# A change to a kernel

A Trainium2 kernel in raw Bass. Each change is traced through the code before it is run; then its result is given, and at the end why.

## The inputs

From the reference program:

~~~python
kernel_name = 'mk_conv_attn_hybrid_d2_conv_nchw512_r2_86bd14'
~~~

The reference program's inputs, by name, type and shape:

~~~text
x: float32 [4, 256, 32, 32]
L0_conv_norm_gamma: float32 [256]
L0_conv_norm_beta: float32 [256]
L0_conv_wq: float32 [256, 256]
L0_conv_bq: float32 [256]
L0_conv_wk: float32 [256, 256]
L0_conv_bk: float32 [256]
L0_conv_wv: float32 [256, 256]
L0_conv_bv: float32 [256]
L0_conv_wp: float32 [256, 256]
L0_conv_bp: float32 [256]
L1_attn_q_w: float32 [256, 256]
L1_attn_k_w: float32 [256, 256]
L1_attn_v_w: float32 [256, 256]
L1_attn_o_w: float32 [256, 256]
L1_attn_gate_w: float32 [512, 256]
L1_attn_up_w: float32 [512, 256]
L1_attn_down_w: float32 [256, 512]
L1_attn_norm1_w: float32 [256]
L1_attn_norm2_w: float32 [256]
L1_ffn_gate_w: float32 [8, 256]
L1_ffn_w1: float32 [8, 1024, 256]
L1_ffn_b1: float32 [8, 1024]
L1_ffn_w2: float32 [8, 256, 1024]
L1_ffn_b2: float32 [8, 256]
~~~

## The kernel

This version passes the check below. Parts that the changes do not touch are left out, as marked.

~~~python
from contextlib import ExitStack
import concourse.bass as bass
from concourse import mybir
F32 = mybir.dt.float32
F32R = mybir.dt.float32r
F16 = mybir.dt.float16
U32 = mybir.dt.uint32
ALU = mybir.AluOpType
ACT = mybir.ActivationFunctionType
AX = mybir.AxisListType
P = 128
B = 4
C = 256
T = 1024
CC = C // P
# ... lines 16 to 21 left out
class Scope:
# ... lines 23 to 29 left out
    def sem(self, name):
        sem = self.ctx.enter_context(self.nc.semaphore(f"{self.tag}_{name}"))
# ... lines 32 to 62 left out
def prepare_weights(nc, tag, units, ident, fold, further=()):
    with ExitStack() as ctx:
        s = Scope(nc, ctx, tag)
        value, (out_hi, out_lo), (dst_hi, dst_lo), value_bias, out_bias, fold_bias, fold_bias_loaded = fold
# ... lines 67 to 75 left out
        turned = [s.ps(f"turned{i}", [P, 512]) for i in range(3)]
# ... lines 77 to 82 left out
        with nc.Block() as block:
# ... lines 84 to 94 left out
            def _(pe):
                for n, (u, k) in enumerate(strips):
# ... lines 97 to 101 left out
                    for o in range(w.shape[0] // P):
                        last = pe.transpose(turned[n % 3][:, o * P:(o + 1) * P], view(u)[:, o, k * P:(k + 1) * P], ident[:, :])
                    last.then_inc(turned_full, 1)
                    if k == w.shape[1] // P - 1:
                        pe.wait_ge(turned_full, n + 1)
                        pe.sem_inc(unit_read, 1)
# ... lines 108 to 119 left out
            def _(act):
                for n, (u, k) in enumerate(strips):
# ... lines 122 to 126 left out
                    act.activation(hi[:, k, :], turned[n % 3][:, 0:w.shape[0]], ACT.Copy, scale=CW_GAIN).then_inc(hi_done, 1)
# ... lines 128 to 132 left out
            def _(dve):
                for n, (u, k) in enumerate(strips):
# ... lines 135 to 139 left out
                    dve.scalar_tensor_tensor(lo[:, k, :], turned[n % 3][:, 0:w.shape[0]], CW_GAIN, hi[:, k, :],
# ... lines 141 to 257 left out
def conv_attention(nc, xs, x1, scale, shift, norm, w, bias, bias_loaded, fold_bias, ident, token_weights, token_parts, pieces, last_rows):
    SCALE = float(C) ** -0.5 / CW_GAIN ** 2
    UNITS, LAG = 12, 3
    SLOTS = 4
    STEPS = B * QB
    HALF = QB // 2
    with ExitStack() as ctx:
# ... lines 265 to 285 left out
        turned = [s.sem(f"turned{i}") for i in range(SLOTS)]
# ... lines 287 to 290 left out
        whole = dict(token_weights)
# ... lines 292 to 305 left out
        with nc.Block() as block:
            @block.sync
            def _(sp):
# ... lines 309 to 325 left out
                for n in range(STEPS):
# ... lines 327 to 330 left out
                    sp.dma_start_transpose(pt_hi[q][:, :, :], ph_hi[q][:, :]).then_inc(turned[q], 16)
                    sp.wait_ge(ph_lo_done, n + 1)
                    sp.dma_start_transpose(pt_lo[q][:, :, :], ph_lo[q][:, :]).then_inc(turned[q], 16)
# ... lines 334 to 346 left out
            def _(pe):
# ... lines 348 to 380 left out
                def weighted(n):
# ... lines 382 to 393 left out
                    pe.wait_ge(turned[q], 32 * (n // SLOTS + 1))
# ... lines 395 to 414 left out
            def _(act):
# ... lines 416 to 436 left out
                def exps(b, i):
# ... lines 438 to 444 left out
                    if n >= SLOTS:
                        act.wait_ge(turned[n % SLOTS], 32 * (n // SLOTS))
# ... lines 447 to 577 left out
D = C
H = 8
HD = D // H
# ... lines 581 to 583 left out
PAIRS = NT // 2
# ... lines 585 to 591 left out
def token_block(nc, x1, t2, ident, ident_h, w, t1, mixed, norm1_w, norm2_w, pieces, weight_turns, carried, gate_loads):
# ... lines 593 to 602 left out
    with ExitStack() as ctx:
# ... lines 604 to 611 left out
        stack = s.sb("stack", [P, 2, 2, 2, H, 4, HD], F16)
        qkT = s.sb("qkT", [P, 2, H, T], F16)
# ... lines 614 to 631 left out
        names = ("half_inv", "half_attn", "half_hi", "half_lo", "consts", "x_loaded0", "x_loaded1", "x_loaded2", "x_loaded3", "norm_loaded", "stats_done", "front_scal", "front_act", "late_scal", "late_act", "res_done", "u_done", "h_done",
                 "hsq_done", "h_full", "hT_hi", "hT_lo", "qkv_full", "qk_copied", "v_copied", "gsq_done", "fac_done",
                 "scaled", "squared", "summed", "stack_hi", "stack_dup", "stack_lo", "stack_x", "turned0", "turned1",
                 "score_full", "exp_done", "av_step", "inv_done", "attn_done", "aT_hi", "aT_lo",
                 "o_full", "x2_done", "x2sq_done", "h2_done", "h2_full", "h2T_hi", "h2T_lo", "gate_full", "silu_done", "ffprod_done",
                 "ff_hi_done", "ff_lo_done", "down_full", "o_added", "t2_done", "t2_stored", "part_turned0", "part_turned1", "part_kept0", "part_kept1", "log_done", "alpha_done", "row_stats", "row_mv_done", "row_var_done", "row_root_done", "passed")
        S = {n: s.sem(n) for n in names}
# ... lines 639 to 649 left out
        with nc.Block() as block:
            @block.gpsimd
            def _(pool):
# ... lines 653 to 655 left out
                for slot in range(2):
                    pool.memset(stack[:, slot, :, :, :, 3, :], 0.0).then_inc(S["consts"], 1)
                pool.wait_ge(S["consts"], 5)
                pool.affine_select(out=later[:, :], in_=later[:, :], compare_op=ALU.is_ge, fill=-BARRIER, base=0,
                                   pattern=[[1, P]], channel_multiplier=-1).then_inc(S["consts"], 1)
                pool.affine_select(out=barrier[:, :], in_=barrier[:, :], compare_op=ALU.not_equal, fill=BARRIER, base=0,
                                   pattern=[[-1, P]], channel_multiplier=1).then_inc(S["consts"], 1)
                for slot in range(2):
                    pool.memset(stack[:, slot, 0, :, :, 3, 2:4], 1.0).then_inc(S["consts"], 1)
                    pool.memset(stack[:, slot, 1, :, :, 3, 0:2], 1.0).then_inc(S["consts"], 1)
                def second_high(b):
                    for pr in range(PAIRS):
                        pool.wait_ge(S["stack_hi"], b * 3 * PAIRS + (3 * pr + 1))
                        pool.sem_inc(S["passed"], 1)
                        st = stack[:, pr % 2, 0, :, :, :, :]
                        pool.tensor_copy(st[:, :, :, 2, :], st[:, :, :, 0, :]).then_inc(S["stack_dup"], 1)
                pieces.load(pool, EARLY)
                pieces.load(pool, EARLY + 1)
                late_ends = (EARLY, EARLY + 5, EARLY + 10, *(len(pieces.splits) for _ in range(2)))
                for b in range(B):
                    second_high(b)
                    pieces.run(pool, late_ends[b], late_ends[b + 1], len(pieces.splits))
                pieces.stored(pool, len(pieces.splits))
            CONSTS = 11
            @block.sync
            def _(sp):
                def load(b, pr):
                    sp.wait_ge(S["res_done"], b * PAIRS)
                    sp.dma_start(t1[:, 2 * pr:2 * pr + 2, :], x1.rearrange("b (n t p) d -> b n p t d", p=P, t=2)[b, pr]).then_inc(S[f"x_loaded{pr}"], 16)
                def store(b, prs):
                    for pr in prs:
                        sp.wait_ge(S["t2_done"], b * PAIRS + (pr + 1))
                        sp.dma_start(t2.rearrange("(b n t p) d -> b n p t d", p=P, t=2, n=PAIRS)[b, pr],
                                     res[:, 2 * pr:2 * pr + 2, :]).then_inc(last_stored if isinstance(b, int) and b == B - 1 else S["t2_stored"], 16)
                def turn(b, pr):
                    sp.wait_ge(S["stack_x"], b * PAIRS + (pr + 1))
                    sp.wait_ge(S["stack_dup"], b * PAIRS + (pr + 1))
                    if pr == 0 and (not isinstance(b, int) or b > 0):
                        sp.wait_ge(S["score_full"], b * 2 * NS)
                    sp.sem_inc(S["passed"], 1)
                    for t in (2 * pr, 2 * pr + 1):
                        for side in range(2):
                            sp.dma_start_transpose(qkT[:, side, :, t * P:(t + 1) * P],
                                                   stack[:, pr % 2, side, t % 2, :, :, :].rearrange("p h g d -> p (h g d)")).then_inc(S[f"turned{pr % 2}"], 16)
                def turn_part(n):
                    q, (src, k, _) = n % 2, weight_turns[n]
                    sp.wait_ge(S[f"part_kept{q}"], 16 * (n // 2))
                    sp.dma_start_transpose(part_buf[q].rearrange("p (k r) -> p k r", k=k), src).then_inc(S[f"part_turned{q}"], 16)
                def keep_part(n):
                    q = n % 2
                    sp.wait_ge(S[f"part_turned{q}"], 16 * (n // 2 + 1))
                    sp.dma_start(weight_turns[n][2], part_buf[q]).then_inc(S[f"part_kept{q}"], 16)
                def turn_parts(b, first, last):
                    if first == 0:
                        for q in range(2):
                            sp.wait_ge(pieces.parts_stored[q], 16 * TURNS_PER_BATCH * (b + 1))
                        sp.wait_ge(S["stack_lo"], (b + 1) * 2 * PAIRS)
                        turn_part(TURNS_PER_BATCH * b)
                    for n in range(TURNS_PER_BATCH * b + first, TURNS_PER_BATCH * b + last):
                        if n + 1 < TURNS_PER_BATCH * (b + 1):
                            turn_part(n + 1)
                        keep_part(n)
                for pr in range(PAIRS):
                    load(0, pr)
                for dst, src in ((n1, norm1_w), (n2, norm2_w)):
                    sp.dma_start(dst[:, :], src.rearrange("(a d) -> a d", a=1).to_broadcast((P, D))).then_inc(S["norm_loaded"], 16)
                for dst, src, sem in gate_loads:
                    sp.dma_start(dst, src, allow_slow_non_contiguous=True).then_inc(sem, 16)
                for pr in range(PAIRS):
                    turn(0, pr)
                turn_parts(0, 0, 2)
                for b in range(1, B):
                    for pr in range(PAIRS):
                        load(b, pr)
                    turn_parts(b - 1, 2, TURNS_PER_BATCH)
                    store(b - 1, (0, 1))
                    turn(b, 0)
                    turn(b, 1)
                    turn(b, 2)
                    store(b - 1, (2,))
                    turn(b, 3)
                    store(b - 1, (3,))
                    turn_parts(b, 0, 2)
                turn_parts(B - 1, 2, TURNS_PER_BATCH)
                store(B - 1, range(PAIRS))
                sp.wait_ge(S["t2_stored"], 16 * PAIRS * (B - 1))
            @block.tensor
            def _(pe):
                def h_turned(b, pr):
                    pe.wait_ge(S["h_done"], b * NT + (2 * pr + 2))
                    for c in range(CC):
                        for t in range(2):
                            last = pe.transpose(bank[:, h_bank(b, pr), (c * 2 + t) * P:(c * 2 + t + 1) * P],
                                                h[:, 2 * pr + t, c * P:(c + 1) * P], ident[:, :])
                    last.then_inc(S["h_full"], 1)
                def qkv(b, t):
                    wh, wl = w["qkv"]
                    pe.wait_ge(S["hT_lo"], b * PAIRS + (t // 2 + 1))
                    pe.wait_ge(S["qk_copied"], b * NT + t)
                    if t == 0:
                        pe.wait_ge(S["attn_done"], b * NR)
# ... lines 757 to 765 left out
                def attention(b, nb):
                    for slot in range(2):
                        pe.wait_ge(S[f"turned{slot}"], b * 128 + 64)
# ... lines 769 to 772 left out
                    def scores(m):
# ... lines 774 to 776 left out
                        if (r, kb) == (2, 0):
                            for slot in range(2):
                                pe.wait_ge(S[f"turned{slot}"], b * 128 + 128)
                        for p in range(2):
# ... lines 781 to 783 left out
                            for i in range(2):
                                hh = 4 * hg + 2 * p + i
                                last = pe.matmul(bank[:, 2 * (n % 2) + i, q0:512], qkT[:, 1, hh, kb * P:(kb + 1) * P],
                                                 qkT[:, 0, hh, qh * 512 + q0:(qh + 1) * 512], start=True, stop=not diagonal[m])
# ... lines 788 to 942 left out
            def _(act):
# ... lines 944 to 946 left out
                def lengths(b, ts):
                    for t in ts:
                        act.wait_ge(S["h_done"], b * NT + (t + 1))
                        act.wait_ge(S["hsq_done"], b * NT + t)
                        act.activation(junk[:, :], h[:, t, :], ACT.Square, accum_out=hsq[:, t:t + 1]).then_inc(S["hsq_done"], 1)
                def length_roots(b):
                    act.wait_ge(S["hsq_done"], (b + 1) * NT)
                    act.activation(ta[:, 0:NT], hsq[:, :], ACT.Sqrt, scale=0.25).then_inc(S["front_act"], 1)
                def h_high(b, pr):
                    act.wait_ge(S["h_full"], b * PAIRS + (pr + 1))
                    act.wait_ge(S["qkv_full"], b * 2 * NT + 4 * max(pr - 1, 0))
                    act.activation(hT[pr % 2][0][:, :, :], bank[:, h_bank(b, pr), :].rearrange("p (c q) -> p c q", c=CC), ACT.Copy, scale=X_GAIN).then_inc(S["hT_hi"], 1)
                def logs(b):
                    act.wait_ge(S["front_scal"], b * FRONT_DVE + 11)
                    act.activation(ta[:, 0:NT], tc[:, 0:NT], ACT.Ln).then_inc(S["front_act"], 1)
                    act.activation(tb[:, 0:NT], td[:, 0:NT], ACT.Ln).then_inc(S["front_act"], 1)
                def qk_copy(b, t):
                    act.wait_ge(S["qkv_full"], b * 2 * NT + (2 * t + 1))
                    act.activation(qk[:, t, :, :], bank[:, 6, :], ACT.Copy, scale=UNGAIN).then_inc(S["qk_copied"], 1)
                    act.wait_ge(S["qk_copied"], b * NT + (t + 1))
                    for side in range(2):
                        act.wait_ge(S["gsq_done"], b * 2 * NT + (2 * t + side))
                        act.activation(junk_qk[:, :], qk[:, t, side, :], ACT.Square,
                                       accum_out=gsq[:, t, side:side + 1]).then_inc(S["gsq_done"], 1)
                def qk_roots(b):
                    act.wait_ge(S["gsq_done"], (b + 1) * 2 * NT)
                    act.wait_ge(S["alpha_done"], b + 1)
                    act.activation(ta[:, :], gsq[:, :, :], ACT.Sqrt).then_inc(S["front_act"], 1)
                def tanhs(b):
                    act.wait_ge(S["front_scal"], b * FRONT_DVE + 16)
                    act.activation(tc[:, :], tb[:, :], ACT.Tanh).then_inc(S["front_act"], 1)
                def stack_high(b, pr):
                    act.wait_ge(S["scaled"], b * PAIRS + (pr + 1))
                    if pr >= 2 or not isinstance(b, int) or b > 0:
                        act.wait_ge(S[f"turned{pr % 2}"], b * 128 + pr // 2 * 64)
                    act.wait_ge(S["summed"], b * PAIRS + max(pr - 1, 0))
                    act.activation(squares[pr], qk[:, 2 * pr:2 * pr + 2, :, :].rearrange("p a b c -> p (a b c)"),
                                   ACT.Square).then_inc(S["squared"], 1)
                    act.activation(stack[:, pr % 2, 0, :, :, 0, :],
                                   qk[:, 2 * pr:2 * pr + 2, 0, :].rearrange("p t (h d) -> p t h d", h=H), ACT.Copy).then_inc(S["stack_hi"], 1)
                    for t in range(2):
                        act.activation(stack[:, pr % 2, 1, t, :, 0:2, :],
                                       qk[:, 2 * pr + t, 1, :].rearrange("p (h g d) -> p h g d", h=H, g=1).to_broadcast((P, H, 2, HD)),
                                       ACT.Copy).then_inc(S["stack_hi"], 1)
                def attention(b, nb):
                    for m in range(NS):
                        q0 = first_query(m)
                        act.wait_ge(S["av_step"], b * NS + max(m - 1, 0))
                        for p in range(2):
                            n = 2 * m + p
                            act.wait_ge(S["score_full"], b * 2 * NS + n + 1)
                            src = bank[:, 2 * (n % 2):2 * (n % 2) + 2, q0:512]
                            act.activation(probs[:, m % 2, 2 * p:2 * p + 2, q0:512], src, ACT.Exp, scale=SCALE).then_inc(S["exp_done"], 1)
                        if steps[m][1] == 2 and steps[m][0] > 0:
                            aT(b, steps[m][0] - 1)
                        if m in (O_STEP + 3, O_STEP + 4):
                            late_squares(b, m - O_STEP - 3)
                        if m == ROOT_STEP:
                            late_roots(b, 0)
                            if nb is not None:
                                norm_roots(nb)
                        if m == ROOT_STEP + 3:
# ... lines 1009 to 1028 left out
                    if n >= 2:
                        act.wait_ge(S["ffprod_done"], b * 2 * FC + (n - 1))
                    act.activation(probs[:, 0, n % 2, :], bank[:, 2 * (n % 2), :], ACT.Silu, scale=UNGAIN).then_inc(S["silu_done"], 1)
                def ff_high(b, n):
                    act.wait_ge(S["ffprod_done"], b * 2 * FC + (n + 1))
                    act.wait_ge(S["down_full"], b * PAIRS + n // FC * 2)
                    act.activation(ff_hi[:, n % FC, :], probs[:, 1, n % 2, :], ACT.Copy, scale=X_GAIN * UNGAIN).then_inc(S["ff_hi_done"], 1)
                def last_aT(b):
                    hg, qh = rounds[NR - 1]
                    for half, (attn_sem, hi_sem) in enumerate((("half_attn", "half_hi"), ("attn_done", "aT_hi"))):
                        act.wait_ge(S[attn_sem], b + 1 if half == 0 else b * NR + NR)
                        ts = slice(qh * 512 + half * 256, qh * 512 + (half + 1) * 256)
                        act.activation(turned_hi[:, hg, ts], attn_buf(NR - 1)[:, half * 256:(half + 1) * 256], ACT.Copy, scale=X_GAIN).then_inc(S[hi_sem], 1)
                def aT(b, r):
                    hg, qh = rounds[r]
                    act.wait_ge(S["attn_done"], b * NR + r + 1)
                    act.activation(turned_hi[:, hg, qh * 512:(qh + 1) * 512], attn_buf(r), ACT.Copy, scale=X_GAIN).then_inc(S["aT_hi"], 1)
                def first_front():
                    norm_roots(0)
                    h_high(0, 0)
                    h_high(0, 1)
                    lengths(0, range(NT))
                    length_roots(0)
                    logs(0)
                    for pr in range(PAIRS):
                        qk_copy(0, 2 * pr)
                        qk_copy(0, 2 * pr + 1)
                        if pr + 2 < PAIRS:
                            h_high(0, pr + 2)
                    qk_roots(0)
                    tanhs(0)
                    act.wait_ge(S["consts"], CONSTS)
                    for pr in range(PAIRS):
                        stack_high(0, pr)
                def late(b, nb):
                    silu(b, 0)
                    last_aT(b)
                    h_high(nb, 1)
                    silu(b, 1)
                    lengths(nb, range(0, 4))
                    qk_copy(nb, 0)
                    late_squares(b, 2)
                    late_squares(b, 3)
                    ff_high(b, 0)
                    qk_copy(nb, 1)
                    h_high(nb, 2)
                    late_roots(b, 1)
                    ff_high(b, 1)
                    qk_copy(nb, 2)
                    lengths(nb, range(4, NT))
                    length_roots(nb)
                    qk_copy(nb, 3)
                    silu(b, 2)
                    h2_high(b, 2)
                    h_high(nb, 3)
                    ff_high(b, 2)
                    qk_copy(nb, 4)
                    h2_high(b, 3)
                    logs(nb)
                    for t in range(5, NT):
                        qk_copy(nb, t)
                    qk_roots(nb)
                    silu(b, 3)
                    tanhs(nb)
                    ff_high(b, 3)
                    silu(b, 4)
                    stack_high(nb, 0)
                    ff_high(b, 4)
                    stack_high(nb, 1)
# ... lines 1098 to 1103 left out
                    stack_high(nb, 2)
                    stack_high(nb, 3)
# ... lines 1106 to 1131 left out
            def _(dve):
# ... lines 1133 to 1137 left out
                def statistics(b):
# ... lines 1139 to 1144 left out
                    dve.sem_inc(S["passed"], 1)
# ... lines 1146 to 1231 left out
                def stack_low(b, pr):
# ... lines 1233 to 1236 left out
                    for side in range(2):
                        dve.wait_ge(S["stack_hi"], b * 3 * PAIRS + (3 * pr + 1 + 2 * side))
                        st = stack[:, pr % 2, side, :, :, :, :]
                        src = qk[:, ts, side, :].rearrange("p t (h d) -> p t h d", h=H)
                        dve.tensor_tensor(st[:, :, :, 1 + side, :], src, st[:, :, :, 0, :], ALU.subtract).then_inc(S["stack_lo"], 1)
                    dve.wait_ge(S["summed"], b * PAIRS + (pr + 1))
                    for side in range(2):
                        row = 2 * side
                        x = stack[:, pr % 2, side, :, :, 3, row:row + 2]
                        sq = sq2[:, pr % 2, :, side, :]
# ... lines 1247 to 1249 left out
                    for side in range(2):
                        row = 2 * side
                        x = stack[:, pr % 2, side, :, :, 3, row:row + 2]
                        sq = sq2[:, pr % 2, :, side, :]
                        last = dve.scalar_tensor_tensor(x[:, :, :, 1], sq, -0.5, x[:, :, :, 0], ALU.mult, ALU.subtract)
                        if side == 1:
                            last.then_inc(S["stack_x"], 1)
# ... lines 1257 to 1285 left out
                def row_statistics(b, ts, last):
                    dve.wait_ge(S["t2_done"], b * PAIRS + ts.stop // 2)
                    dve.sem_inc(S["passed"], 1)
# ... lines 1289 to 1291 left out
                    dve.sem_inc(S["passed"], 1)
# ... lines 1293 to 1455 left out
                    second_norm(b, 1)
                    for n in range(2 * FC):
                        if n < 2 * FC - 1:
                            if n == FC:
                                add(b, 0)
                                add(b, 1)
                            ff_product(b, n + 1)
                        ff_low(b, n)
                        if n == 1:
                            h2_low(b, 2)
                        if n == 2:
                            h2_low(b, 3)
                    row_statistics(b, range(NT // 2), False)
                    add(b, 2)
                    row_statistics(b, range(NT // 2, 3 * NT // 4), False)
                    add(b, 3)
                    row_statistics(b, range(3 * NT // 4, NT), True)
                first_front()
                attention(0, 1)
                late(0, 1)
                with dve.Fori(1, B - 1) as b:
                    attention(b, b + 1)
                    late(b, b + 1)
                attention(B - 1, None)
                last_late(B - 1)
                dve.wait_ge(S["t2_done"], B * PAIRS)
E_N = 8
HID = 1024
HC = HID // P
TILES = B * T // P
TOPK = 2
GT = 2
GS = GT * P
PAIRED = TILES * TOPK // GT
SINGLE = E_N - 1
GROUPS = PAIRED + SINGLE
REGION = TILES // GT
ROW = 2 * D + 16
GAIN = 64.0
HID_GAIN = 16.0
TURNS = 4
def route_and_experts(nc, acc, rows, ident, gT, gate_loaded, w1_turned, w2_turned, b1T, b1_loaded, b2, w1T, w2T, w_loaded, expert_of, carried, out):
    PER = TILES // TURNS
    PICKS = PER * TOPK
    COLS = PAIRED * GT + SINGLE
    AHEAD = 3
    ODD = 2 * PAIRED * GS
    row_mv, row_root, last_rows, last_stored = carried
    t2 = acc[0:B * T, :]
    with ExitStack() as ctx:
        s = Scope(nc, ctx, "moe")
        shared = s.sb("shared", [P, 2 * PER * D])
        tok = [shared[:, i * PER * D:(i + 1) * PER * D].rearrange("p (t d) -> p t d", t=PER) for i in range(2)]
        tok += [last_rows, tok[0]]
        hid = last_rows[:, :, :].rearrange("p t d -> p (t d)").rearrange("p (c q) -> p c q", c=HC)
        halves = shared[:, :].bitcast(F16).rearrange("p (n c q) -> p n c q", n=4, c=HC)
        hid_hi, hid_lo = [halves[:, i, :, :] for i in range(2)], [halves[:, 2 + i, :, :] for i in range(2)]
        hot = shared[:, :].bitcast(F16)
        in_col = [hot[:, i * PICKS * P:(i + 1) * PICKS * P].rearrange("p (n q) -> p n q", n=PICKS) for i in range(2)]
        of_col = [hot[:, (2 * P + i * COLS) * PICKS:(2 * P + (i + 1) * COLS) * PICKS].rearrange("p (n q) -> p n q", n=PICKS) for i in range(2)]
        ends = s.sb("ends", [P, 2 * PER * 2 * D], F16)
        xrow = [ends[:, i * PER * 2 * D:(i + 1) * PER * 2 * D].rearrange("p (t r) -> p t r", t=PER) for i in range(2)]
# ... lines 1518 to 1540 left out
        before, all_ones = s.sb("before", [P, P], F16), s.sb("all_ones", [P, P], F16)
# ... lines 1542 to 1546 left out
        token_f = s.sb("token_f", [P, TILES])
        spare, gap = s.sb("spare", [P, COLS + 1]), s.sb("gap", [P, COLS])
        pos, lane, column = (s.sb(n, [P, TILES * TOPK]) for n in ("pos", "lane", "column"))
        lane_h, column_h = (s.sb(n, [P, TILES * TOPK], F16) for n in ("lane_h", "column_h"))
        diff, ratio = s.sb("diff", [P, PER]), s.sb("ratio", [P, PER])
        count = s.sb("count", [P, E_N])
        compared = s.sb("compared", [P, 2 * E_N * REGION])
        cmp = compared[:, :].rearrange("p (e a t) -> p e a t", e=E_N, a=2)
        full_e = s.sb("full_e", [P, E_N, 2])
        scan, mine = s.sb("scan", [P, 2, 2, E_N]), s.sb("mine", [P, 2, E_N])
        base_e, odd_e, above_e, least_e = (s.sb(n, [P, E_N]) for n in ("base_e", "odd_e", "above_e", "least_e"))
        pairs_all, odds_all, until = s.sb("pairs_all", [P, 1]), s.sb("odds_all", [P, 1]), s.sb("until", [P, 2, E_N])
        cmp_g = compared[:, 0:PAIRED * SINGLE].rearrange("p (s e) -> p s e", e=SINGLE)
        cmp_s = s.sb("cmp_s", [P, 2, SINGLE, SINGLE])
        expert_f, either, second = s.sb("expert_f", [P, GROUPS]), s.sb("either", [P, 2, SINGLE]), s.sb("second", [P, SINGLE])
        beyond, odd = s.sb("beyond", [P, TILES * TOPK]), s.sb("odd", [P, TILES * TOPK])
        empty, above = s.sb("empty", [P, COLS]), s.sb("above", [P, COLS])
        slots = s.sb("slots", [P, COLS], U32)
        hbank = s.ps("hbank", [P, HC, GS])
        ybank = [s.ps(f"ybank{i}", [P, GT, D]) for i in range(2)]
        xbank = [s.ps(f"xbank{i}", [P, 512]) for i in range(2)]
        sums, images = (w1T[:, i * (E_N // 2):(i + 1) * (E_N // 2), :, :, :].rearrange("p e a k h -> p (e a k h)").bitcast(F32) for i in range(2))
        sums = sums.rearrange("p (b t d) -> p b t d", b=B, t=T // P)
        images = images.rearrange("p (b c t) -> p b c t", b=B, c=CC)
        out_bank = [hbank[:, 2 * n:2 * n + 2, :].rearrange("p c q -> p (c q)") for n in range(4)]
        out_bank += [x[:, :] for x in xbank] + [x[:, :, :].rearrange("p t d -> p (t d)") for x in ybank]
        lbank, pbank = (hbank[:, c, 0:PER * E_N].rearrange("p (t e) -> p t e", e=E_N) for c in (6, 4))
        cbank, table = hbank[:, 2, 0:E_N], hbank[:, 0, 0:COLS]
        names = ("consts", "narrowed", "tok1", "tok2", "tok3", "xT0", "xT1", "got0", "got1", "got2", "got3",
                 "var_done", "root_done", "rstd_done", "x_done", "x_hi", "x_lo", "x_stored0", "x_stored1", "blank_stored", "extra_stored",
                 "xT_full", "xT_copied", "logit_full", "logit_copied", "top_done", "idx_done", "choice_kept", "oh_done", "member_done",
                 "added_done", "sofar_done", "exp_done", "ratio_done", "weights_set", "placed", "prefix_kept", "counted", "plan", "keyed",
                 "lane_hot", "col_hot", "col_valued", "spread", "slots_known", "which_set", "whither_set", "weighed",
                 "bias_loaded", "h_full", "gelu_done", "hi_done", "lo_done", "y_full", "ysum_done", "y_done", "added", "passed",
                 *(f"sums_loaded{i}" for i in range(2 * B)), "image_full", "image_copied", "image_copied_act", "image_stored")
        S = {n: s.sem(n) for n in names}
        t2_v = t2.rearrange("(a t p) d -> a p t d", p=P, t=PER)
        rows_v = rows.rearrange("(a p) r -> a p r", p=P)
        batch = (B - 1, *range(B - 1))
        CONSTS, NARROWED = 15 + TURNS, 3
        KEYED, WHOLE = 4, 1.5 * 2.0 ** 23
        LOOPS = (PAIRED - 2 * AHEAD) // 4
        def all_tiles(eng, step):
            for j in range(AHEAD):
                step(j, j)
            with eng.Fori(0, LOOPS) as i:
                for r in range(4):
                    step(i * 4 + (AHEAD + r), (AHEAD + r) % 4)
            for j in range(AHEAD + 4 * LOOPS, GROUPS):
                step(j, j % 4)
        def paired(j):
            return not isinstance(j, int) or j < PAIRED
        def columns(j):
            return GT if paired(j) else 1
        def first_column(j):
            return j * GT if paired(j) else PAIRED * GT + (j - PAIRED)
        def arrived(j, r, every):
            if paired(j):
                return (j - r) * (16 * GT // every) + 16 * GT
            return 16 * GT * (PAIRED // every) + 16 * ((j - PAIRED) // every + 1)
        def image_copies(eng, copy, sem, parity):
            for b in range(B):
                for n in range(parity, 2 * CC, 2):
                    eng.wait_ge(S["image_full"], b * 2 * CC + n + 1)
                    copy(images[:, b, n // 2, n % 2 * 512:(n % 2 + 1) * 512], out_bank[b % 2 * 4 + n]).then_inc(sem, 1)
# ... lines 1612 to 1614 left out
        with nc.Block() as block:
            @block.sync
            def _(sp):
                def load_tok(a):
                    sp.dma_start(tok[a][:, :, :], t2_v[batch[a]]).then_inc(S[f"tok{a}"], 16)
                def load_weights(e):
                    sp.dma_start(w1T[:, e, :, :, :].rearrange("p a k h -> p a (k h)"), w1_turned[e]).then_inc(w_loaded, 16)
# ... lines 1622 to 1641 left out
                def step(j, r):
# ... lines 1643 to 1646 left out
                    sp.sem_inc(S["passed"], 1)
# ... lines 1648 to 1663 left out
            def _(pool):
# ... lines 1665 to 1688 left out
                def gather(j, r):
                    n = columns(j)
                    pool.tensor_copy(which[r][:, 0:n], slots[:, bass.ds(first_column(j), n)]).then_inc(S["which_set"], 1)
                    pool.wait_ge(S["which_set"], j + 1)
                    pool.sem_inc(S["passed"], 1)
# ... lines 1694 to 1696 left out
                pool.wait_ge(S["slots_known"], 1)
# ... lines 1698 to 1704 left out
                def step(j, r):
                    n = columns(j)
                    pool.tensor_copy(whither[r][:, 0:n], slots[:, bass.ds(first_column(j), n)]).then_inc(S["whither_set"], 1)
                    if not early(j, 1):
                        q = (r + 1) % 2
                        pool.wait_ge(S[f"xT{q}"], arrived(j - 1, q, 2))
                        pool.wait_ge(S["weighed"], j * 3)
# ... lines 1712 to 1715 left out
                    pool.wait_ge(S["whither_set"], j + 1)
                    pool.wait_ge(S["y_done"], j + 1)
                    pool.sem_inc(S["passed"], 1)
# ... lines 1719 to 1726 left out
            def _(pe):
# ... lines 1728 to 1764 left out
                for a in range(TURNS):
                    pe.wait_ge(S["lane_hot"], a + 1)
                    pe.wait_ge(S["col_valued"], a + 1)
# ... lines 1768 to 1770 left out
                    last.then_inc(S["spread"], 1)
                def expert(j):
                    return pe.value_load(expert_of[0:1, bass.ds(j, 1)], min_val=0, max_val=E_N - 1)
                def up(j, r):
                    q, e = r % 2, expert(j)
                    pe.wait_ge(S[f"xT{q}"], arrived(j, q, 2))
                    own = slice(0, columns(j) * P)
                    for c in range(HC):
                        if c % 2 == 0 and not early(j, 1):
                            pe.wait_ge(S["gelu_done"], j * HC - (HC - 2 - c))
                        n = 0
                        for wp, xp in ((0, 0), (0, 1), (1, 0)):
                            for k in range(CC):
                                last = pe.matmul(hbank[:, c, own], w1T[:, e, wp, k, c * P:(c + 1) * P], rowT[q][:, xp * CC + k, own],
                                                 start=n == 0, stop=n == 5)
                                n += 1
                        if c % 2 == 1:
                            last.then_inc(S["h_full"], 1)
                def down(j, r):
                    q, e = r % 2, expert(j)
                    pe.wait_ge(S["lo_done"], j + 1)
                    if not early(j, 2):
                        pe.wait_ge(S["ysum_done"], j - 1)
                    for t in range(columns(j)):
                        n = 0
                        for c in range(HC):
                            for hp, wp in ((0, 0), (0, 1), (1, 0)):
                                last = pe.matmul(ybank[q][:, t, :], (hid_hi, hid_lo)[hp][q][:, c, t * P:(t + 1) * P], w2T[:, e, wp, c, :],
                                                 start=n == 0, stop=n == 3 * HC - 1)
                                n += 1
                    last.then_inc(S["y_full"], 1)
                def step(j, r):
                    up(j, r)
                    if not early(j, 1):
                        down(j - 1, (r - 1) % 4)
                pe.wait_ge(S["slots_known"], 1)
                pe.wait_ge(w_loaded, 16 * 2 * E_N)
                all_tiles(pe, step)
                down(GROUPS - 1, (GROUPS - 1) % 4)
                for b in range(B):
                    for n in range(2 * CC):
                        c, h = n // 2, n % 2
                        pe.wait_ge(S[f"sums_loaded{2 * b + h}"], 16)
                        if b >= 2:
                            pe.wait_ge((S["image_copied"], S["image_copied_act"])[n % 2], (b - 2) * CC + n // 2 + 1)
                        for i in range(4):
                            last = pe.transpose(out_bank[b % 2 * 4 + n][:, i * P:(i + 1) * P], sums[:, b, h * 4 + i, c * P:(c + 1) * P], ident[:, :])
                        last.then_inc(S["image_full"], 1)
            @block.scalar
            def _(act):
                def store_extra(a):
                    act.wait_ge(S["weights_set"], 3 * (a + 1))
                    act.dma_start(rows_v[batch[a] * PER:(batch[a] + 1) * PER, :, D:ROW // 2].rearrange("t p r -> p t r"),
                                  extra[:, a * PER:(a + 1) * PER, :].bitcast(U32), allow_slow_non_contiguous=True).then_inc(S["extra_stored"], 16)
                def x_high(a, half):
                    ts = slice(half * PER // 2, (half + 1) * PER // 2)
                    act.wait_ge(S["x_done"], a * PER + ts.stop)
                    if a >= 2 and half == 0:
                        act.wait_ge(S[f"x_stored{a % 2}"], 16)
                    act.activation(xrow[a % 2][:, ts, 0:D], tok[a][:, ts, :], ACT.Copy, scale=GAIN).then_inc(S["x_hi"], 1)
                def exps(a):
                    act.wait_ge(S["choice_kept"], 2 * (a + 1))
                    act.wait_ge(S["weights_set"], 3 * a)
                    act.activation(ratio[:, :], diff[:, :], ACT.Exp).then_inc(S["exp_done"], 1)
                act.wait_ge(S["var_done"], 1)
                act.activation(row_root[:, TILES - PER:TILES], last_var[:, :], ACT.Sqrt).then_inc(S["root_done"], 1)
                for a in range(TURNS):
                    for i in range(PER):
                        if a and i == 4:
                            exps(a - 1)
                        act.wait_ge(S["xT_full"], a * PER + i + 1)
                        if a or i > 1:
                            act.wait_ge(S["logit_full"], a * PER + i - 1)
                        act.activation(xT[:, i % 2, :, :], xbank[i % 2][:, 0:CC * P].rearrange("p (c q) -> p c q", c=CC), ACT.Copy).then_inc(S["xT_copied"], 1)
                        if a == 0 and i in (1, 3):
                            x_high(0, i // 2)
                        if a + 1 < TURNS and i in (5, 7):
                            x_high(a + 1, i // 2 - 2)
                    if a:
                        store_extra(a - 1)
                exps(TURNS - 1)
                store_extra(TURNS - 1)
                for a in range(TURNS):
                    act.wait_ge(S["col_hot"], a + 1)
                    for i in range(PER):
                        picks = of_col[a % 2][:, i * TOPK:(i + 1) * TOPK, :]
                        last = act.activation(picks, picks, ACT.Copy, scale=token_f[:, a * PER + i:a * PER + i + 1])
                    last.then_inc(S["col_valued"], 1)
                act.wait_ge(S["slots_known"], 1)
                act.dma_start(b2r, b2.rearrange("(a e) d -> a e d", a=1).to_broadcast((P, E_N, D))).then_inc(S["bias_loaded"], 16)
                act.wait_ge(b1_loaded, 16)
                def step(j, r):
                    e = act.value_load(expert_of[0:1, bass.ds(j, 1)], min_val=0, max_val=E_N - 1)
                    if not early(j, 1):
                        act.wait_ge(S["lo_done"], j)
                    for c in range(HC):
                        act.wait_ge(S["h_full"], j * (HC // 2) + (c // 2 + 1))
                        own = slice(0, columns(j) * P)
                        act.activation(hid[:, c, own], hbank[:, c, own], ACT.Gelu, bias=b1T[:, e, c:c + 1],
                                       scale=1.0 / (GAIN * GAIN)).then_inc(S["gelu_done"], 1)
                all_tiles(act, step)
                image_copies(act, lambda o, i: act.activation(o, i, ACT.Copy), S["image_copied_act"], 1)
            @block.vector
            def _(dve):
                def deviations():
                    dve.tensor_scalar(last_var[:, :], row_mv[:, TILES - PER:TILES, 1], LN_EPS, None, ALU.add).then_inc(S["var_done"], 1)
                    dve.wait_ge(S["root_done"], 1)
                    dve.reciprocal(rstd[:, :], row_root[:, :]).then_inc(S["rstd_done"], 1)
                    dve.wait_ge(S["rstd_done"], 1)
                def normalise(a):
                    if a:
                        dve.wait_ge(S[f"tok{a}"], 16)
                    src = tok[a] if a else last_rows
                    for i in range(PER):
                        t = batch[a] * PER + i
                        dve.tensor_scalar(tok[a][:, i, :], src[:, i, :], row_mv[:, t, 0:1], rstd[:, t:t + 1], ALU.subtract, ALU.mult).then_inc(S["x_done"], 1)
                def low_parts(a):
                    dve.wait_ge(S["x_hi"], 2 * (a + 1))
                    dve.scalar_tensor_tensor(xrow[a % 2][:, :, D:2 * D], tok[a][:, :, :], GAIN, xrow[a % 2][:, :, 0:D], ALU.mult, ALU.subtract).then_inc(S["x_lo"], 1)
# ... lines 1890 to 1916 left out
                def token_weights(a):
                    dve.wait_ge(S["exp_done"], a + 1)
                    dve.tensor_scalar(diff[:, :], ratio[:, :], 1.0, None, ALU.add).then_inc(S["ratio_done"], 1)
# ... lines 1920 to 1922 left out
                    dve.tensor_tensor(fields[a][:, :, 1], ratio[:, :], fields[a][:, :, 0], ALU.mult).then_inc(S["weights_set"], 1)
# ... lines 1924 to 2019 left out
                def one_hots(a):
                    if a >= 2:
                        dve.wait_ge(S["spread"], a - 1)
                    dve.tensor_tensor(of_col[a % 2][:, :, :],
                                      column_h[:, a * PICKS:(a + 1) * PICKS].rearrange("p (n q) -> p n q", q=1).to_broadcast((P, PICKS, COLS)),
                                      col_no[:, :].rearrange("p (n q) -> p n q", n=1).to_broadcast((P, PICKS, COLS)), ALU.is_equal).then_inc(S["col_hot"], 1)
                    dve.tensor_tensor(in_col[a % 2][:, :, :],
                                      lane_h[:, a * PICKS:(a + 1) * PICKS].rearrange("p (n q) -> p n q", q=1).to_broadcast((P, PICKS, P)),
                                      lane_no[:, :].rearrange("p (n q) -> p n q", n=1).to_broadcast((P, PICKS, P)), ALU.is_equal).then_inc(S["lane_hot"], 1)
                def slot_tokens(n):
                    dve.wait_ge(S["spread"], TURNS)
# ... lines 2031 to 2035 left out
                    dve.tensor_tensor(slots[:, 0:COLS], table, empty[:, :], ALU.add).then_inc(S["slots_known"], 1)
# ... lines 2037 to 2058 left out
                def weigh(j, r):
# ... lines 2060 to 2062 left out
                    dve.scalar_tensor_tensor(first_w[:, 0:n], got_fields[r][:, 0:n, 2], e, got_fields[r][:, 0:n, 0], ALU.is_equal, ALU.mult).then_inc(S["weighed"], 1)
                    dve.scalar_tensor_tensor(second_w[:, 0:n], got_fields[r][:, 0:n, 2], e, got_fields[r][:, 0:n, 1], ALU.not_equal, ALU.mult).then_inc(S["weighed"], 1)
                    dve.wait_ge(S["weighed"], j * 3 + 2)
                    dve.tensor_tensor(pick_w[r][:, 0:n], first_w[:, 0:n], second_w[:, 0:n], ALU.add).then_inc(S["weighed"], 1)
# ... lines 2067 to 2073 left out
                def out(j, r):
# ... lines 2075 to 2080 left out
                    dve.scalar_tensor_tensor(y[q][:, 0:n, :], ybank[q][:, 0:n, :], 1.0 / (GAIN * HID_GAIN),
                                             b2r[:, bass.ds(e, 1), :].to_broadcast((P, n, D)), ALU.mult, ALU.add).then_inc(S["ysum_done"], 1)
                    dve.wait_ge(S["ysum_done"], j + 1)
                    dve.wait_ge(S["weighed"], j * 3 + 3)
# ... lines 2085 to 2097 left out
def build(nc, x, p, out):
    x1 = nc.dram_tensor("x1_scratch", (B, T, C), F32).ap()
    acc = nc.dram_tensor("acc_scratch", (B * T + GT * P, D), F32).ap()
    rows = nc.dram_tensor("rows_scratch", (B * T + GT * P, ROW // 2), U32).ap()
# ... lines 2102 to 2105 left out
    weight_turns = [(parts[part, e], k, turned[e, :, part, :]) for parts, k, turned in ((w1_parts, CC, w1_turned), (w2_parts, HC, w2_turned))
# ... lines 2107 to 2111 left out
    with ExitStack() as whole:
# ... lines 2113 to 2127 left out
        at, parts = 0, {}
# ... lines 2129 to 2160 left out
        with ExitStack() as ctx:
            s = Scope(nc, ctx, "l2")
            w1T, w2T = s.sb("w1T", [P, E_N, 2, CC, HID], F16), s.sb("w2T", [P, E_N, 2, HC, D], F16)
            expert_of = s.sb("expert_of", [1, GROUPS], mybir.dt.int32)
            w_loaded = s.sem("w_loaded")
            route_and_experts(nc, acc, rows, ident, gT, gate_loaded, w1_turned, w2_turned, b1T, b1_loaded, p["L1_ffn_b2"],
                              w1T, w2T, w_loaded, expert_of, carried, out)
# ... lines 2168 to 2184 left out
~~~

## The check

Each version is built for the chip and then run in the instruction-level simulator with its race detector on. The run must end, and the outputs must be finite and agree with the reference within bounds. A version can fail by a data race, a semaphore race, a deadlock, NaN or inf, wrong values, a read of memory that it has not written, or a refusal by the build. The simulator fills memory that was never written with NaN and refuses most reads of bytes that still belong to an earlier tile.

## Change 1, to the kernel above

~~~diff
--- before.py
+++ after.py
@@ -687,6 +687,13 @@
                         sp.wait_ge(S["t2_done"], b * PAIRS + (pr + 1))
                         sp.dma_start(t2.rearrange("(b n t p) d -> b n p t d", p=P, t=2, n=PAIRS)[b, pr],
                                      res[:, 2 * pr:2 * pr + 2, :]).then_inc(last_stored if isinstance(b, int) and b == B - 1 else S["t2_stored"], 16)
+                def first_turn(pr):
+                    sp.wait_ge(S["stack_x"], pr + 1)
+                    sp.wait_ge(S["stack_dup"], pr + 1)
+                    sp.sem_inc(S["passed"], 1)
+                    for side in range(2):
+                        sp.dma_start_transpose(qkT[:, side, :, 2 * pr * P:(2 * pr + 1) * P],
+                                               stack[:, pr % 2, side, 0, :, :, :].rearrange("p h g d -> p (h g d)")).then_inc(S[f"turned{pr % 2}"], 16)
                 def turn(b, pr):
                     sp.wait_ge(S["stack_x"], b * PAIRS + (pr + 1))
                     sp.wait_ge(S["stack_dup"], b * PAIRS + (pr + 1))
@@ -722,7 +729,7 @@
                 for dst, src, sem in gate_loads:
                     sp.dma_start(dst, src, allow_slow_non_contiguous=True).then_inc(sem, 16)
                 for pr in range(PAIRS):
-                    turn(0, pr)
+                    first_turn(pr)
                 turn_parts(0, 0, 2)
                 for b in range(1, B):
                     for pr in range(PAIRS):
@@ -975,6 +982,12 @@
                 def tanhs(b):
                     act.wait_ge(S["front_scal"], b * FRONT_DVE + 16)
                     act.activation(tc[:, :], tb[:, :], ACT.Tanh).then_inc(S["front_act"], 1)
+                def second_turn(pr):
+                    act.wait_ge(S["stack_x"], pr + 1)
+                    act.wait_ge(S["stack_dup"], pr + 1)
+                    for side in range(2):
+                        act.dma_start_transpose(qkT[:, side, :, (2 * pr + 1) * P:(2 * pr + 2) * P],
+                                                stack[:, pr % 2, side, 1, :, :, :].rearrange("p h g d -> p (h g d)")).then_inc(S[f"turned{pr % 2}"], 16)
                 def stack_high(b, pr):
                     act.wait_ge(S["scaled"], b * PAIRS + (pr + 1))
                     if pr >= 2 or not isinstance(b, int) or b > 0:
@@ -1058,8 +1071,13 @@
                     qk_roots(0)
                     tanhs(0)
                     act.wait_ge(S["consts"], CONSTS)
+                    stack_high(0, 0)
                     for pr in range(PAIRS):
-                        stack_high(0, pr)
+                        if pr == 1:
+                            stack_high(0, 1)
+                        second_turn(pr)
+                        if pr and pr + 1 < PAIRS:
+                            stack_high(0, pr + 1)
                 def late(b, nb):
                     silu(b, 0)
                     last_aT(b)
~~~

### Trace

1. The diff, hunk by hunk.
 - Hunk 1 adds `first_turn(pr)` on SP: waits `stack_x`, `stack_dup`; two transposes (side 0, 1) from `stack[:, pr % 2, side, 0]` into `qkT[:, side, :, 2*pr*P:(2*pr+1)*P]`; +16 each on `turned{pr % 2}`.
 - Hunk 2 replaces `turn(0, pr)` by `first_turn(pr)` for batch 0.
 - Hunk 3 adds `second_turn(pr)` on ACT: same two waits, two transposes from `stack[..., 1, ...]` into columns `(2*pr+1)*P:(2*pr+2)*P`, +16 each on the same semaphore.
 - Hunk 4 reorders ACT's batch 0 front: `stack_high(0, 0)`, then a loop mixing `second_turn` and the other `stack_high` calls.

2. Indices and shapes. The old `turn` used `for t in (2 * pr, 2 * pr + 1)` with source index `t % 2` and destination `t * P:(t + 1) * P`. For pr=0, SP takes t=0 into 0:128 and ACT t=1 into 128:256. For pr=3, SP takes 768:896 and ACT 896:1024. Each source is 128 partitions by H*4*HD = 8*4*32 = 1024 fp16 values, and the destination is [128, 8, 128]. The shapes and coverage are unchanged, and the destinations of the two queues are disjoint.

3. Legality. The Trainium skill, in its DMA page, allows the plain DMA transpose from SP or ACT, needs a 2-byte dtype and an SBUF destination, and a partition count that is a multiple of 16. F16, SBUF and 128 satisfy these. ACT already issues DMAs in `store_extra`.

4. Semaphore counts. Old: four transposes per pair, 64 per pair. New: 2*16 from SP plus 2*16 from ACT = 64. Per batch each `turned` semaphore receives two pairs, 128, which agrees with `b * 128 + 64` and `b * 128 + 128` in PE `attention`. Batch 1 starts from 128 on each, as before.

5. Can `turned0 >= 64` be met by a wrong mixture, such as three of pair 0's transposes plus one of pair 2's? Pair 2's transposes wait `stack_x >= 3`. That needs DVE `stack_low(0, 2)`, which waits `stack_hi >= 7`. The seventh increment comes from `stack_high(0, 2)`, which first waits `turned{0}` at `0*128 + 2//2*64` = 64. So pair 2 can add nothing until all four of pair 0's increments have landed. The same holds for pair 3 on `turned1`, through `stack_high(0, 3)`. The value 128 needs all eight. Batch 1's increments come behind `stack_high(1, 0)` and `stack_high(1, 1)`, which wait 128. Two queues share a semaphore, but every wait is for a full sum, so the partial-count warning of the DMA page does not apply.

6. Who wrote the bytes that ACT's transposes read? Group 0 and side 1's groups 0 and 1 are ACT's own writes. ACT issue order would not be enough for a DMA, but the wait `stack_x >= pr + 1` carries it: DVE waits `stack_hi >= 3*pr + 1` and `3*pr + 3` in `stack_low` before the instruction with `then_inc(S["stack_x"], 1)`. All three ACT writes of the pair are thereby complete. Pool's group 2 copy is covered by `stack_dup`. DVE's low parts and row 3 come ahead of `stack_x` in `stack_low`; some of its inner lines (1247-1249) are left out. The Pool constants are covered by `act.wait_ge(S["consts"], CONSTS)`. Batch 0 is written before it is read.

7. Overwrite of `stack`. `stack_high(0, 2)` writes slot 0 after `turned0 >= 64`, hence after both queues have read it. Pool's `second_high` and DVE's writes for pair 2 follow `stack_hi`, which follows that wait. Batch 1's `stack_high(1, 0)` waits 128 and covers pair 2's ACT transposes.

8. Overwrite of `qkT`. SP's `turn(1, 0)` waits `score_full >= 2*NS`. PE's later scores stand behind both `turned` waits at 128, so all ACT writes precede them. This closes the write-after-write between queues.

9. The missing `sem_inc(S["passed"], 1)` in `second_turn`. No printed line waits on `passed`. SP's `turn_parts` runs several waits straight into `turn_part`'s transpose without it, so the increment is not needed for order in the printed code.

10. ACT order after hunk 4, by hand: `stack_high(0,0)`; pr=0: `second_turn(0)`, no `stack_high` because `if pr and` is false; pr=1: `stack_high(0,1)`, `second_turn(1)`, `stack_high(0,2)`; pr=2: `second_turn(2)`, `stack_high(0,3)`; pr=3: `second_turn(3)`. Each `stack_high` runs once, with no duplicate and no loss.

11. Can ACT block for ever in `second_turn(0)`? It needs `stack_x = 1` and `stack_dup = 1` before `stack_high(0,1)` has run. Pool's `second_high` for pair 0 needs `stack_hi >= 1`, given by `stack_high(0,0)`. DVE's printed part of `stack_low(0,0)` needs `stack_hi >= 1` and 3 and `summed >= 1`, with pair 0's `squared` already given. All of these come from pair 0. If DVE demanded `squared = 2` (from `stack_high(0,1)`) before finishing pair 0, the cycle would be closed: ACT on `stack_x`, DVE on `squared`. `sq2[:, pr % 2]` and `squares[pr]` would permit a sum running one pair ahead. The sum's place, lines 1146-1231 and 1233-1236, and DVE's `first_front` are left out. The printed lines show no such demand, so this stays open as a risk.

12. The later trips of that loop. `stack_high(0,2)` waits `turned0 >= 64`: ACT's two came from `second_turn(0)`, SP's two from `first_turn(0)`, both already released. `summed >= 1` is implied by `stack_x >= 1`. `stack_high(0,3)` waits `turned1 >= 64`, supplied by `second_turn(1)` and `first_turn(1)`. SP's earlier work (loads, gate loads) does not wait on ACT's reordered part. No cycle among the printed waits.

13. Two transposing streams. SP's and ACT's transposes of one pair are released by the same waits and run together; SP's `turn_parts(0, 0, 2)` may also overlap `second_turn(3)`. The Trainium skill's DMA page says that two transposing streams in flight at once silently corrupt both destinations on the chip, and asks for the later stream to wait for the earlier one's full count. No line here does that. It is a genuine hazard on silicon. The check, however, is the simulator: the bytes do not overlap and every reader is ordered, so its stated race rule (same memory) is not met. Whether it models the crossbar is not stated.

14. Weighing. Addresses, counts, producers and reuse all close. Two risks remain: a hidden DVE order that needs pair 1's squares before pair 0 is stacked (a hang), and the crossbar overlap being flagged. The riskiest new access is ACT's read of `stack[..., 1, ...]`, closed by `act.wait_ge(S["stack_x"], pr + 1)` with `act.wait_ge(S["stack_dup"], pr + 1)` and, for reuse, by `act.wait_ge(S[f"turned{pr % 2}"], ...)`. On the printed lines the forecast is a narrow pass, with a hang as the next likeliest result.

Verdict before the run: it passes the check (chance of passing: 52 in 100).

### Result

The version failed with a data race.

~~~text
RaceCondition: Serialization hazard (transpose DMA then transpose DMA): the earlier instruction completes at semaphore $207 >= 16 and engine Activation has only waited for $207 >= 0 when the current instruction issues; two descriptor streams (different issuing engines or SWDGE queues) may have crossbar transposes in flight at the same time. On trn2 both complete with status ok while whole source rows can land in the wrong columns of both destinations. Make that engine wait for the value the earlier instruction completes at, its full completion count: a smaller count, or waiting only until the earlier instruction has issued, is not enough.
Earlier instruction:
I-3885 :  SP DmaTransposeAnt out=[dt.float16@block_qkT_set:[[16384, 128], [1024, 8], [1, 128]]] in=[dt.float16@block_stack_set:[[8192, 128], [1, 1024]]] tile_src_rows=16 tile_src_cols=128  update:S[block_turned0]+=16
Current instruction:
I-7091 : ACT DmaTransposeAnt wait:S[block_stack_dup]>=1 out=[dt.float16@block_qkT_set+128:[[16384, 128], [1024, 8], [1, 128]]] in=[dt.float16@block_stack_set+1024:[[8192, 128], [1, 1024]]] tile_src_rows=16 tile_src_cols=128  update:S[block_turned0]+=16
~~~

## Trying a fix

Step 13 found this fault: SP's I-3885 completes at $207 (turned0) >= 16, yet ACT's I-7091, from second_turn(0), issues having waited only for 0. Each handover needs the full count: ACT 32 above the pair's base, SP 64, and turned1 >= 128 before turn_parts(0, 0, 2).

~~~diff
--- before.py
+++ after.py
@@ -689,4 +689,6 @@
                                      res[:, 2 * pr:2 * pr + 2, :]).then_inc(last_stored if isinstance(b, int) and b == B - 1 else S["t2_stored"], 16)
                 def first_turn(pr):
+                    if pr:
+                        sp.wait_ge(S[f"turned{(pr + 1) % 2}"], (pr + 1) // 2 * 64)
                     sp.wait_ge(S["stack_x"], pr + 1)
                     sp.wait_ge(S["stack_dup"], pr + 1)
@@ -731,4 +733,5 @@
                 for pr in range(PAIRS):
                     first_turn(pr)
+                sp.wait_ge(S["turned1"], 128)
                 turn_parts(0, 0, 2)
                 for b in range(1, B):
@@ -984,4 +987,5 @@
                     act.activation(tc[:, :], tb[:, :], ACT.Tanh).then_inc(S["front_act"], 1)
                 def second_turn(pr):
+                    act.wait_ge(S[f"turned{pr % 2}"], pr // 2 * 64 + 32)
                     act.wait_ge(S["stack_x"], pr + 1)
                     act.wait_ge(S["stack_dup"], pr + 1)
~~~

Each pair now runs SP's two transposes, then ACT's two, then the next pair; SP's waits are 64, 64 and 128, ACT's 32, 32, 96 and 96. The counted increments precede every later one on the same semaphore, and no printed wait closes a cycle. Remaining risks are a hidden DVE demand for pair 1's squares, and a detector that ignores the barrier between blocks for other transposes. Both look smaller than the cure. Chance of passing: 83 in 100.

The patched version passed the check.

The run confirms that the three waits satisfy the check and that the alternation does not deadlock; the patched version was not run on a chip. The patch cures the fault and keeps the split of batch 0 between SP and ACT. It gives up the overlap of the two queues' transposes, which the rule forbids. No run tested one of the waits alone, and no other printed place needs one.

## Why change 1 failed

The deciding rule comes from the message and, for the chip, from the Trainium skill's DMA page: crossbar transposes from two descriptor streams must not be in flight together, and disjoint bytes do not help, because the crossbar is shared. Before the change `turn(0, pr)` kept every transpose of batch 0 shown on SP, one stream. On a chip the unpatched change could put source rows into wrong columns of both destinations with status ok.

The trace in hindsight. Step 13 found the hazard and then dismissed it: "its stated race rule (same memory) is not met". The check as printed states no such rule; step 13 read it in, although it left open whether the simulator models the crossbar. The absence of a handover wait in both directions should have set the forecast.

Step 14 then ranked a hang as the next likeliest result, ahead of a rule already found broken.

Step 11's possible cycle does not exist: the patched version keeps the order of `stack_high` and `second_turn`, and its run ended. The counts in steps 4, 5 and 10 hold on recount.

To carry over. When a change leaves crossbar transposes on more than one stream (SP, ACT, or a GpSimd queue that gathers with transpose), check that the later stream waits for the full completion count of the earlier stream's transposes, at every handover and in both directions, even where sources and destinations are disjoint.
